# A change to a kernel

A Trainium2 kernel in raw Bass. Each change is traced through the code before it is run; then its result is given, and at the end why.

## The inputs

From the reference program:

~~~python
kernel_name = 'mk_vit_tower_cls_d1_tok_img768_r4_fd944c'
~~~

The reference program's inputs, by name, type and shape:

~~~text
x: float32 [16, 3, 96, 96]
cls_tok: float32 [1, 1, 192]
L0_tok_W: float32 [192, 3, 16, 16]
L0_tok_b: float32 [192]
L0_attn_W_q: float32 [192, 192]
L0_attn_W_k: float32 [192, 192]
L0_attn_W_v: float32 [192, 192]
L0_attn_W_o: float32 [192, 192]
L0_ffn_Wg: float32 [192, 8]
L0_ffn_bg: float32 [8]
L0_ffn_W1: float32 [8, 192, 768]
L0_ffn_b1: float32 [8, 768]
L0_ffn_W2: float32 [8, 768, 192]
L0_ffn_b2: float32 [8, 192]
~~~

## The kernel

This version passes the check below. Parts that the changes do not touch are left out, as marked.

~~~python
import concourse.bass as bass
from concourse import mybir
from contextlib import ExitStack, nullcontext
F32 = mybir.dt.float32
BF16 = mybir.dt.bfloat16
FP16 = mybir.dt.float16
F32R = mybir.dt.float32r
I32 = mybir.dt.int32
U32 = mybir.dt.uint32
ALU = mybir.AluOpType
ACT = mybir.ActivationFunctionType
AX = mybir.AxisListType
IMAGES = 16
SEQ = 37
GROUP = 3
TOK = GROUP * SEQ
N = IMAGES * SEQ
TILES = -(-N // TOK)
ROWS = [min(TOK, N - t * TOK) for t in range(TILES)]
D = 192
DA, DB = 128, D - 128
HEADS, HD = 12, 16
LH = 3
LD = LH * HD
HALF = 2 * LD
# ... lines 26 to 28 left out
E = 8
F = 768
FC = F // 128
EPS = 1e-5
BLK = 128
CAP = -(-N // BLK) * BLK
MAXB = CAP // BLK
SPARE = E * CAP
NB = (2 * N - E) // BLK + E
MINB = -(-2 * N // BLK)
C_TOK, C_GATE, C_IDX, C_X = 0, 1, 3, 3 + E
PAY = C_X + D
XIN = PAY + DB
# ... lines 42 to 61 stand in the diff
    n = mybir.dt.size(dt)
# ... lines 63 to 69 left out
        self.nc, self.at, self.end = nc, at, end
# ... lines 71 to 78 left out
def vit_block(nc, patches, w_tok, tok_rows, w_qkv, rope, packed_first, packed_rest, w1_a, w1_bb, w1_b, b1, w2,
              pad_rows, out):
    xs = nc.dram_tensor("dispatched", (SPARE + BLK, PAY), F32, kind="Internal").ap()
    ctx = ExitStack()
    with ctx:
        def sem(name):
            return ctx.enter_context(nc.semaphore(name))
        bank = [ctx.enter_context(nc.psum_tensor(f"bank{i}", [128, 512], F32)) for i in range(8)]
        slab = ctx.enter_context(nc.sbuf_tensor("slab", [128, (nc.sbuf_bytes_remaining - 64) // 4], F32))
        start = -(-(nc.sbuf_base - slab.shape[1] * 4) // 32) * 32
        top = nc.sbuf_base
        keep = Region(nc, start, top)
        first_pack = keep("first_pack", [128, words(FIRST_PARTS)])
        rest_pack = keep("rest_pack", [128, words(REST_PARTS)])
        def part(pack, parts, name):
            at = 0
            for other, (shape, dt) in parts.items():
                w = part_words(shape, dt)
                if other == name:
# ... lines 98 to 100 left out
                    flat = pack[0:shape[0], at:at + n * mybir.dt.size(dt) // 4]
                    return flat if dt == F32 else flat.bitcast(dt)
# ... lines 103 to 112 stand in the diff
        stats = keep("stats", [TOK, TILES, 6])
        mv = keep("mv", [TOK, TILES, 2])
# ... lines 115 to 120 stand in the diff
        hn2t = keep("hn2t", [HALF + 1, 2, 2, TOK])
        after_spent = keep.at
# ... lines 123 to 125 left out
        pay = keep("pay", [TOK, TILES, PAY])
# ... lines 127 to 129 left out
        gexp = keep("gexp", [TOK, TILES, 8])
        gsum = keep("gsum", [TOK, TILES])
        grec = keep("grec", [TOK, TILES])
# ... lines 133 to 140 stand in the diff
        table = keep("table", [128, NB])
        tablei = keep("tablei", [128, T_COLS], I32)
        spent = Region(nc, spent_at, after_spent)
        taken = spent("taken", [128, 3, BLK], F32R)
        y = spent("y", [BLK, 2, D])
        b1hi_sb = Region(nc, spent_at, after_spent)("b1hi_sb", [E, F], F32R)
        w_at = keep.at
# ... lines 148 to 167 stand in the diff
        y1 = moe("y1", [BLK, D])
# ... lines 169 to 174 stand in the diff
        qk = early("qk", [TOK, TILES, 2 * D])
        vp = early("vp", [TOK, TILES, QUADS, GROUP, PC])
        first = Region(nc, early.at, top)
# ... lines 178 to 182 left out
        second = Region(nc, early.at, first.at)
# ... lines 184 to 186 left out
        qs = second("qs", [HALF, 2, GROUP, LH, SEQ])
        ks = second("ks", [HALF, 2, 2, TOK])
# ... lines 189 to 194 stand in the diff
        ld_attn = sem("ld_attn")
# ... lines 196 to 202 left out
        hn_ready = sem("hn_ready")
# ... lines 204 to 213 left out
        qs_ready = sem("qs_ready")
        s_done = sem("s_done")
        less_ready = sem("less_ready")
# ... lines 217 to 227 left out
        gexp_ready = sem("gexp_ready")
        b2_split = sem("b2_split")
        chosen_ready = sem("chosen_ready")
        rank_done = sem("rank_done")
        row_ready = sem("row_ready")
        scattered = sem("scattered")
        out_first = sem("out_first")
        count_done = sem("count_done")
        table_ready = sem("table_ready")
# ... lines 237 to 245 left out
        b1_rows = sem("b1_rows")
        lo_dve = sem("lo_dve")
        lo_pool = sem("lo_pool")
        early_free = sem("early_free")
        xin_ld = [sem(f"xin_ld{b}") for b in range(2)]
        xt_done = sem("xt_done")
        xhi_ready = sem("xhi_ready")
        xlo_ready = sem("xlo_ready")
        gate_ready = sem("gate_ready")
# ... lines 255 to 261 left out
        y_ready = sem("y_ready")
# ... lines 263 to 269 stand in the diff
            return lambda b: engine.If(live > b) if b >= MINB else nullcontext()
        block = ctx.enter_context(nc.Block())
        @block.sync
        def _(sp):
# ... lines 274 to 303 left out
            sp.wait_ge(early_free, 1)
            for e in range(EARLY, E):
                load_raw(e)
# ... lines 307 to 324 stand in the diff
        def _(pool):
# ... lines 326 to 330 left out
            def split_w2(e):
                pool.wait_ge(w2_hi, e + 1)
                hl = we[:, e, W2_HL:WCOLS].rearrange("p (f c) -> p f c", c=2 * D)
                whole = raw[e][:, W2_HL:WCOLS].rearrange("p (f c) -> p f c", c=2 * D)
                nc.gpsimd.tensor_tensor(hl[:, :, D:2 * D], whole[:, :, D:2 * D], hl[:, :, 0:D], ALU.subtract)\
                    .then_inc(lo_pool, 1)
            def split_w1(e):
                pool.wait_ge(w1_hi, e + 1)
                nc.gpsimd.tensor_tensor(we[:, e, A_LO:A_LO + F], raw[e][:, A_LO:A_LO + F], we[:, e, A_HI:A_HI + F],
                                        ALU.subtract)
                nc.gpsimd.tensor_tensor(we[0:DB, e, B_LO:B_LO + F], raw[e][0:DB, B_LO:B_LO + F],
                                        we[0:DB, e, B_HI:B_HI + F], ALU.subtract).then_inc(lo_pool, 1)
            def bias_rows(e0, e1):
                if e1 > EARLY:
# ... lines 345 to 352 stand in the diff
                for j in range(2):
                    pool.indirect_dma_start(xs, bass.IndirectOffsetOnAxis(ap=rowu[0:n, t, j:j + 1], axis=0),
                                            pay[0:n, t, :], None).then_inc(scattered, 16)
            for s in range(2):
                pool.dma_start(out[N + s * BLK:N + s * BLK + BLK, :], pad_rows[:, s, C_X:PAY]).then_inc(added[s], 16)
# ... lines 358 to 364 left out
            for t in range(TILES):
                n = ROWS[t]
                pool.wait_ge(rope_ready, t + 1)
                nc.gpsimd.tensor_tensor(qk[0:n, t, :], ropec[0:n, t % 2, :], ropes[0:n, t % 2, :], ALU.add)\
                    .then_inc(qk_ready, 1)
            pool.wait_ge(b1_hi, 1)
            nc.gpsimd.tensor_tensor(b1lo_sb[:, :], b1raw_sb[:, :], b1hi_sb[:, :], ALU.subtract).then_inc(b1_lo, 1)
            pool.wait_ge(b1_lo, 1)
            bias_rows(0, EARLY)
            for t in range(TILES):
                if t < 3:
                    split_w1(t + 1)
                    root(t, 1)
                    split_w2(t + 1)
# ... lines 379 to 382 left out
                if t == 5:
                    split_w1(5)
                if t >= 3:
                    root(t, 1)
                    dispatch(t - 3)
# ... lines 388 to 393 stand in the diff
            ends_at = [pool.value_load(tablei[0:1, T_END + s:T_END + s + 1], min_val=16 * (MINB // 2),
                                       max_val=8 * NB2 + 16) for s in range(2)]
# ... lines 396 to 408 left out
        def _(pe):
# ... lines 410 to 445 left out
            def fill(bk, times):
                for _ in range(times):
                    mm(bank[bk][:, 0:4 * 128], identh_sb[0:TOK, :],
                       onesh_sb[:, :].unsqueeze(1).to_broadcast([TOK, 4, 128]), start=True, stop=True)
# ... lines 450 to 470 left out
            def scores(t):
# ... lines 472 to 487 left out
                last.then_inc(s_done, 1)
            def probs_t(t):
                n = ROWS[t]
                if t >= 1:
# ... lines 492 to 497 stand in the diff
                last.then_inc(pt_done, 1)
            def values(t):
                n = ROWS[t]
                ni = n // SEQ
                if t == 0:
                    pe.wait_ge(ones_ready, 1)
                    pe.wait_ge(v_ready, TILES)
# ... lines 505 to 510 stand in the diff
                    last = mm(o[:, 0:ni, q % 2, :], pt[0:n, q, :], vp[0:n, t, q, 0:ni, :], start=True, stop=True)
                    if q % 2 == 1:
                        last.then_inc(pv_done, 1)
            def attended_t(t):
                ni = ROWS[t] // SEQ
                if t >= 1:
# ... lines 517 to 522 stand in the diff
                        c = f * TOK + SEQ * i
                        last = mm(bank[7][0:HALF, c:c + SEQ], am[:, f, i, :, :].rearrange("p g d -> p (g d)"), pick_sb[:, :],
                                  start=True, stop=True)
                last.then_inc(aot_done, 1)
            def out_project(t):
                n, b = ROWS[t], t % 2
                o = bank[7][0:n, 2 * TOK:2 * TOK + D]
                pe.wait_ge(aot_copied, t + 1)
                mm(o, ident_sb[0:n, 0:n], h[0:n, t, :], start=True, stop=False)
                for f in range(2):
                    last = mm(o, aot[:, b, f, 0:n], wo_sb[:, f, :], start=False, stop=(f == 1))
                last.then_inc(wo_done, 1)
            def gates_t(t):
                n = ROWS[t]
                pe.wait_ge(hn_ready, TILES + t + 1)
                if t >= 1:
                    pe.wait_ge(chosen_ready, t)
                tr(bank[5][0:HALF, 0:n], pay[0:n, t, C_X:C_X + HALF], ident_sb[0:n, 0:n])
                tr(bank[5][0:HALF, TOK:TOK + n], pay[0:n, t, C_X + HALF:PAY], ident_sb[0:n, 0:n])\
                    .then_inc(hnt_done, 1)
            def logits(t):
                n, b = ROWS[t], t % 2
                pe.wait_ge(hnt_copied, TILES + t + 1)
                if t == 0:
                    pe.wait_ge(ones_row, 1)
                    mm(bank[5][0:TOK, IO:IO + E], onesh_sb[0:1, 0:TOK], iota_sb, start=True, stop=True)
                o = bank[5][0:n, LG:LG + E]
                mm(o, hn2t[0:HALF, b, 0, 0:n], wg_sb[0:HALF, 0, :], start=True, stop=False)
                mm(o, hn2t[:, b, 1, 0:n], wg_sb[:, 1, :], start=False, stop=True).then_inc(lg_done, 1)
            def ranks(t):
# ... lines 553 to 572 stand in the diff
                    gates_t(i - 2)
                if i + 1 < TILES:
                    qk_t(i + 1)
                if i >= 1:
# ... lines 577 to 604 stand in the diff
                    if b >= 1:
                        pe.wait_ge(gelu_done, 2 * b - 1 + hf)
                    parts = ((xahi, A_HI), (xalo, A_HI), (xahi, A_LO), (xb1, B_HI), (xb2, B_LO))
                    for i, (x, c) in enumerate(parts):
                        rows = x.shape[0]
# ... lines 610 to 612 left out
            def hidden_t(b):
                for q, (f0, f1) in enumerate(((0, 4), (4, FC))):
                    pe.wait_ge(gelu_done, 2 * b + 2)
                    if b >= 1:
                        pe.wait_ge(htlo_ready, 2 * b - 1 + q)
                    for f in range(f0, f1):
                        last = tr(bank[3 + q][:, (f - f0) * 128:(f - f0) * 128 + 128], hid[:, f * 128:f * 128 + 128],
                                  ident_sb[:, :])
                    last.then_inc(ht_done, 1)
            def layer2(b, expert):
# ... lines 623 to 625 left out
                for f in range(FC):
# ... lines 627 to 629 left out
                    w = we[:, bass.ds(expert, 1), c:c + 2 * D].rearrange("p e c -> p (e c)")
# ... lines 631 to 653 stand in the diff
                    if b + 1 < NB:
# ... lines 655 to 662 left out
        def _(act):
# ... lines 664 to 679 left out
            def round_w1(e):
                act.wait_ge(w_raw[e], 64)
                fn(we[:, e, A_HI:A_HI + F], raw[e][:, A_LO:A_LO + F], ACT.Copy)
                fn(we[:, e, B_HI:B_HI + F], raw[e][:, B_HI:B_HI + F], ACT.Copy).then_inc(w1_hi, 1)
            def round_w2(e):
                act.wait_ge(w_raw[e], 64)
                hl = we[:, e, W2_HL:WCOLS].rearrange("p (f c) -> p f c", c=2 * D)
                whole = raw[e][:, W2_HL:WCOLS].rearrange("p (f c) -> p f c", c=2 * D)
                fn(hl[:, :, 0:D], whole[:, :, D:2 * D], ACT.Copy).then_inc(w2_hi, 1)
# ... lines 689 to 738 left out
            def copy_second(t):
# ... lines 740 to 742 left out
                    act.wait_ge(lg_done, t - 1)
# ... lines 744 to 749 stand in the diff
                fn(gexp[0:n, t, :], gmax[0:n, t, :], ACT.Exp, bias=gneg[0:n, t:t + 1],
                   accum_out=gsum[0:n, t:t + 1]).then_inc(gexp_ready, 1)
            copy_k(0)
            v_parts(TILES - 1)
            for i in range(TILES + 2):
# ... lines 755 to 764 left out
                if i < TILES:
# ... lines 766 to 791 stand in the diff
                    act.wait_ge(ht_done, 2 * b + q + 1)
                    if b >= 1:
                        act.wait_ge(l2_done, b)
                    fn(hthi[:, f0:f1, :], bank[3 + q][:, 0:(f1 - f0) * 128].rearrange("p (f s) -> p f s", s=128),
                       ACT.Copy).then_inc(hthi_ready, 1)
            def output_cross(b):
                act.wait_ge(l2_done, b + 1)
                act.wait_ge(gate_ready, b + 1)
                if b >= 1:
                    act.wait_ge(y_ready, b)
# ... lines 802 to 812 stand in the diff
                        with used(b + 1):
# ... lines 814 to 819 left out
        def _(dve):
            v = nc.vector
            steps = [0]
            def step(ins):
                steps[0] += 1
                ins.then_inc(dve_step, 1)
                dve.wait_ge(dve_step, steps[0])
# ... lines 827 to 831 left out
            def norm_apply(t, rnd):
# ... lines 833 to 835 left out
                if rnd == 0:
                    v.tensor_scalar(hn[0:n, t, :], h[0:n, t, :], mv[0:n, t, 0:1], rstd[0:n, c], ALU.subtract,
                                    ALU.mult).then_inc(hn_ready, 1)
# ... lines 839 to 844 stand in the diff
                v.tensor_tensor(we[:, e, A_LO:A_LO + F], raw[e][:, A_LO:A_LO + F], we[:, e, A_HI:A_HI + F],
                                ALU.subtract)
            def split_w1b(e):
                v.tensor_tensor(we[0:DB, e, B_LO:B_LO + F], raw[e][0:DB, B_LO:B_LO + F],
                                we[0:DB, e, B_HI:B_HI + F], ALU.subtract).then_inc(lo_dve, 1)
            def split_w1(e):
                split_w1a(e)
                split_w1b(e)
            for t in range(TILES + 1):
                if t < TILES:
# ... lines 855 to 858 left out
                    v.tensor_tensor(h[0:n, t, :], bank[t][0:n, 0:D], tokrows_sb[0:n, :], ALU.add).then_inc(h_copied, 1)
                    dve.wait_ge(h_copied, t + 1)
# ... lines 861 to 872 stand in the diff
                                       in1=b2_sb[:, :], op0=ALU.mult, op1=ALU.add).then_inc(b2_split, 1)
# ... lines 874 to 943 left out
            def choose(t):
# ... lines 945 to 949 left out
                v.tensor_reduce(gneg[0:n, t:t + 1], lg, AX.X, ALU.max, negate=True).then_inc(gneg_ready, 1)
                dve.wait_ge(gneg_ready, t + 1)
                step(v.max_index(idx, gmax[0:n, t, :], lg))
                v.tensor_tensor(chosen[0:n, t, :, :], bank[5][0:n, IO:IO + E].unsqueeze(1).to_broadcast([n, 2, E]),
# ... lines 954 to 968 stand in the diff
# ... lines 969 to 974 left out
            for i in range(TILES + 1):
# ... lines 976 to 981 left out
                if i == 0:
                    split_w1b(0)
# ... lines 984 to 1027 stand in the diff
            step(v.tensor_tensor(same[:, 1:NB], same[:, 1:NB], blockids_sb[:, NB2 + NB + 1:NB2 + 2 * NB], ALU.mult))
            v.tensor_tensor(tablei[:, T_TURN + 1:T_TURN + NB], blockids_sb[:, NB2 + 1:NB2 + NB], same[:, 1:NB],
# ... lines 1030 to 1047 stand in the diff
                                            op0=ALU.is_equal, op1=ALU.mult))
                v.tensor_tensor(gblk[:, b:b + 1], gsel[:, b % 2, 0:1], gsel[:, b % 2, 1:2], ALU.add)\
                    .then_inc(gate_ready, 1)
            def hidden_low(b):
                for q, (f0, f1) in enumerate(((0, 4), (4, FC))):
                    dve.wait_ge(hthi_ready, 2 * b + q + 1)
                    v.tensor_tensor(htlo[:, f0:f1, :],
                                    bank[3 + q][:, 0:(f1 - f0) * 128].rearrange("p (f s) -> p f s", s=128),
                                    hthi[:, f0:f1, :], ALU.subtract).then_inc(htlo_ready, 1)
            def output(b):
                dve.wait_ge(y1_ready, b + 1)
                if b >= 2:
# ... lines 1060 to 1071 stand in the diff
                        with used(b + 2):
# ... lines 1073 to 1078 left out
    rows = []
# ... lines 1080 to 1085 left out
    return np.ascontiguousarray(np.concatenate(rows, axis=1)).view(np.float32)
def constants(w_o, w_g, b_g, b2):
# ... lines 1088 to 1104 left out
    first = {"ident": np.eye(128), "image": img[:, None] == np.arange(GROUP)[None, :]}
    rest = {
# ... lines 1107 to 1110 left out
        "pick": key[None, :] == pos[:, None],
# ... lines 1112 to 1122 stand in the diff
        "expert_ids": np.concatenate([np.repeat([0.0, -1.0, 0.0], [E, E, 128 - 2 * E])[:, None], np.zeros((128, 1)),
# ... lines 1124 to 1138 left out
    x, cls_tok, wt, bt, wq, wk, wv, wo, wg, bg, w1, b1, w2, b2 = a
# ... lines 1140 to 1173 left out
~~~

## The check

Each version is built for the chip and then run in the instruction-level simulator with its race detector on. The run must end, and the outputs must be finite and agree with the reference within bounds. A version can fail by a data race, a semaphore race, a deadlock, NaN or inf, wrong values, a read of memory that it has not written, or a refusal by the build. The simulator fills memory that was never written with NaN and refuses most reads of bytes that still belong to an earlier tile. The race detector takes semaphore waits and drains, with what follows from them, as order. Queue order serves between TensorE's matmuls and transposes, except in the row-tile case below; on another engine it does not order a compute instruction's write after an earlier compute instruction's read, whatever the distance. It also counts as data races, when nothing orders them, two engines on one PSUM bank and 32-partition quadrant, reads included; two matmuls from different row tiles of one tiling mode into one bank and quadrant; and two Pool instructions in which different Q7 cores both read or both write the same 16 partitions, the cores being counted from each operand's start partition. A wait on an engine's compute instruction covers its earlier compute instructions. Most reads of SBUF or PSUM bytes last written under another tensor's name are refused, padding included.

## Change 1, to the kernel above

~~~diff
--- before.py
+++ after.py
@@ -42,20 +42,22 @@
 A_HI, A_LO, B_HI, B_LO, W2_HL = 0, F, 2 * F, 3 * F, 4 * F
 WCOLS = 4 * F + FC * 2 * D
 EARLY = 6
+GB = 2
 LG, IO, RK = 2 * TOK, 2 * TOK + E, 2 * TOK
 PC = LD + 1
-FILL_TABLE = 20
+FILL_PROBS, FILL_VALUES, FILL_ATTENDED, FILL_FIRST = 1, 1, 2, 6
 WPARTS = 3
 FH = F // 2
 NB2 = NB + NB % 2
-T_EXP, T_ROW, T_TURN, T_LIVE, T_END, T_COLS = 0, NB, 2 * NB, 3 * NB, 3 * NB + 1, 3 * NB + 3
+T_EXP, T_ROW, T_TURN, T_LIVE, T_END, T_NEED, T_COLS = 0, NB, 2 * NB, 3 * NB, 3 * NB + 1, 3 * NB + 3, 3 * NB + 4
 FIRST_PARTS = {"ident": ((128, 128), F32), "image": ((TOK, GROUP), F32)}
 REST_PARTS = {
     "ident_half": ((128, 128), BF16), "mask": ((TOK, SEQ + 1), BF16), "head_mask": ((HALF, LH), F32),
     "quad_mask": ((HALF, 2), F32), "pick": ((TOK, SEQ), F32), "w_o": ((HALF, 2, D), F32),
     "w_g": ((HALF + 1, 2, E), F32), "iota": ((1, E), BF16), "before": ((TOK, TOK + 1), BF16),
     "ones_half": ((TOK, 128), BF16), "tok_ids": ((TOK, TILES), U32), "row_base": ((1, E), BF16),
-    "steps": ((128, MAXB), F32), "lower8": ((128, E, E), F32), "block_ids": ((128, NB2 + 2 * NB), F32),
+    "steps": ((128, E, MAXB + GB), F32), "slots": ((TOK, GB, BLK), FP16), "rest_base": ((128, E), F32),
+    "row_ids": ((128, NB - GB), F32), "lower8": ((128, E, E), F32), "block_ids": ((128, NB2 + 2 * NB), F32),
     "b2": ((128, D), F32), "expert_ids": ((128, 2 + BLK), F32),
 }
 def part_words(shape, dt):
@@ -103,10 +105,12 @@
                 at += w
         ident_sb, image_sb = (part(first_pack, FIRST_PARTS, k) for k in FIRST_PARTS)
         (identh_sb, mask_sb, headmask_sb, quadmask_sb, pick_sb, wo_sb, wg_sb, iota_sb, before_sb, onesh_sb, tokids_sb,
-         rowbase_sb, steps_sb, lower8_sb, blockids_sb, b2_sb, expertids_sb) = \
+         rowbase_sb, steps_sb, slots_sb, restbase_sb, rowids_sb, lower8_sb, blockids_sb, b2_sb, expertids_sb) = \
             (part(rest_pack, REST_PARTS, k) for k in REST_PARTS)
         wo_sb = wo_sb.rearrange("p (f c) -> p f c", f=2)
         wg_sb = wg_sb.rearrange("p (f c) -> p f c", f=2)
+        steps_sb = steps_sb.rearrange("p (a b) -> p a b", a=E)
+        slots_sb = slots_sb.rearrange("p (a b) -> p a b", a=GB)
         lower8_sb = lower8_sb.rearrange("p (a b) -> p a b", a=E)
         b1lo_sb = keep("b1lo_sb", [E, F], F32R)
         h = keep("h", [TOK, TILES, D])
@@ -115,6 +119,7 @@
         veps = keep("veps", [TOK, TILES])
         rstd = keep("rstd", [TOK, TILES])
         nhalf = keep("nhalf", [128, 1])
+        minus = keep("minus", [128, 1])
         preload = keep("preload", [128, 1])
         spent_at = keep.at
         aot = keep("aot", [HALF, 2, 2, TOK])
@@ -133,8 +138,7 @@
         chosen = keep("chosen", [TOK, TILES, 2, E], BF16)
         b2hi_sb = keep("b2hi_sb", [128, D], F32R)
         b2hl_sb = keep("b2hl_sb", [128, D], F32R)
-        rowsel = keep("rowsel", [TOK, 2, 2, E])
-        rowf = keep("rowf", [TOK, TILES, 2])
+        rowsum = keep("rowsum", [TOK, TILES, GB])
         rowu = keep("rowu", [TOK, TILES, 2], U32)
         blocks = keep("blocks", [128, E])
         ends = keep("ends", [128, E])
@@ -148,20 +152,18 @@
         we = Region(nc, w_at, top)("we", [128, E, WCOLS], F32R)
         raw = [Region(nc, w_at + e * WCOLS * 4, top)(f"raw{e}", [128, WCOLS], F32) for e in range(E)]
         moe = Region(nc, w_at + E * WCOLS * 4, top)
+        scratch = Region(nc, moe.at, top)
         xin = moe("xin", [BLK, 2, XIN])
+        over = scratch("over", [128, E, MAXB + GB])
+        blocks8 = scratch("blocks8", [128, E, E])
+        passed = scratch("passed", [128, 2, NB - GB, E])
+        rest = scratch("rest", [128, E])
+        tmp_nb = scratch("tmp_nb", [128, 2, NB - GB])
+        assert scratch.at <= moe.at
         xahi = moe("xahi", [DA, BLK], F32R)
         xalo = moe("xalo", [DA, BLK], F32R)
         xb1 = moe("xb1", [128, BLK], F32R)
         xb2 = moe("xb2", [DB + 2, BLK], F32R)
-        scratch = Region(nc, moe.at, top)
-        over = scratch("over", [128, E, MAXB])
-        blocks8 = scratch("blocks8", [128, E, E])
-        passed = scratch("passed", [128, 2, NB, E])
-        rest = scratch("rest", [128, E])
-        same = scratch("same", [128, NB])
-        inuse = scratch("inuse", [128, NB2])
-        finals = scratch("finals", [128, 2])
-        tmp_nb = scratch("tmp_nb", [128, 2, NB])
         hid = moe("hid", [BLK, F])
         hthi = moe("hthi", [128, FC, BLK], F32R)
         htlo = moe("htlo", [128, FC, BLK], F32R)
@@ -169,6 +171,10 @@
         gsel = moe("gsel", [BLK, 2, 2])
         gblk = moe("gblk", [BLK, NB])
         tokblk = moe("tokblk", [BLK, NB], U32)
+        xgate = moe("xgate", [BLK, GB, C_IDX + 2])
+        same = moe("same", [128, NB])
+        inuse = moe("inuse", [128, NB2])
+        finals = moe("finals", [128, 2])
         early = Region(nc, w_at + EARLY * WCOLS * 4, top)
         wqkv_sb = early("wqkv_sb", [HALF, 2, 3 * D])
         rope_sb = early("rope_sb", [TOK, 2, D])
@@ -189,6 +195,11 @@
         probs = second("probs", [TOK, QUADS, TOK])
         pt = second("pt", [TOK, QUADS, TOK])
         am = second("am", [TOK, 2, GROUP, 2, LD])
+        xdup = second("xdup", [TOK, TILES, 2 * DB])
+        place = Region(nc, max(second.at, first.at), top)
+        place.at = second.at
+        place_oneh = place("oneh", [TOK, TILES, GB * BLK])
+        oneh = place_oneh
         ld_x = [sem(f"ld_x{t}") for t in range(TILES)]
         ld_w = [sem(f"ld_w{c}") for c in range(WPARTS)]
         ld_embed = sem("ld_embed")
@@ -263,7 +274,18 @@
         added = [sem(f"added{b}") for b in range(2)]
         turns_ready = sem("turns_ready")
         fixed = sem("fixed")
+        xg_ld = sem("xg_ld")
+        late_low = sem("late_low")
+        taken_first = sem("taken_first")
+        gathered = sem("gathered")
+        oneh_ready = sem("oneh_ready")
+        xdup_ready = sem("xdup_ready")
+        pool_step = sem("pool_step")
+        gated = sem("gated")
         dve_step = sem("dve_step")
+        def columns_of(b):
+            at, m = (b * BLK, GB * BLK) if b < GB else (0, BLK)
+            return slice(at, at + BLK), slice(m + at, m + at + BLK)
         def blocks_in_use(engine):
             engine.wait_ge(table_ready, 1)
             live = engine.value_load(tablei[0:1, T_LIVE:T_LIVE + 1], min_val=MINB, max_val=NB)
@@ -307,18 +329,22 @@
             for t in range(TILES - 2, TILES):
                 store_h(t)
             def load_block(b):
+                u = b - GB
                 row = sp.value_load(tablei[0:1, T_ROW + b:T_ROW + b + 1], min_val=0, max_val=SPARE)
-                if b >= 2:
-                    sp.wait_ge(xt_done, b - 1)
+                if u >= 2:
+                    sp.wait_ge(xt_done, u - 1)
                     sp.wait_ge(gate_ready, b - 1)
-                sp.dma_start(xin[:, b % 2, 0:PAY], xs[bass.ds(row, BLK), :]).then_inc(xin_ld[b % 2], 16)
-                sp.dma_start(xin[:, b % 2, PAY:XIN], xs[bass.ds(row, BLK), C_X + DA:PAY]).then_inc(xin_ld[b % 2], 16)
+                sp.dma_start(xin[:, u % 2, 0:PAY], xs[bass.ds(row, BLK), :]).then_inc(xin_ld[u % 2], 16)
+                sp.dma_start(xin[:, u % 2, PAY:XIN], xs[bass.ds(row, BLK), C_X + DA:PAY]).then_inc(xin_ld[u % 2], 16)
+            sp.wait_ge(table_ready, 1)
             sp.wait_ge(scattered, 32 * TILES)
-            sp.wait_ge(table_ready, 1)
-            load_block(0)
-            load_block(1)
+            load_block(GB)
+            for g in range(GB):
+                at = 1 + g * CAP
+                sp.dma_start(xgate[:, g, :], xs[at:at + BLK, 0:C_IDX + 2]).then_inc(xg_ld, 16)
+            load_block(GB + 1)
             used = blocks_in_use(sp)
-            for b in range(2, NB):
+            for b in range(GB + 2, NB):
                 with used(b):
                     load_block(b)
         @block.gpsimd
@@ -345,8 +371,18 @@
                     pool.wait_ge(early_free, 1)
                 pool.dma_start(we[DB:DB + 1, e0:e1, B_LO:B_LO + F], b1[e0:e1, :]).then_inc(b1_rows, 16)
                 pool.dma_start(we[DB + 1:DB + 2, e0:e1, B_LO:B_LO + F], b1lo_sb[e0:e1, :]).then_inc(b1_rows, 16)
+            def gates(t):
+                n = ROWS[t]
+                pool.wait_ge(gexp_ready, t + 1)
+                nc.gpsimd.tensor_tensor(grec[0:n, t:t + 1], gsum[0:n, t:t + 1], minus[0:n, :], ALU.pow)\
+                    .then_inc(pool_step, 1)
+                pool.wait_ge(pool_step, t + 1)
+                nc.gpsimd.tensor_tensor(pay[0:n, t, C_GATE:C_GATE + 2], gexp[0:n, t, 0:2],
+                                        grec[0:n, t:t + 1].to_broadcast([n, 2]), ALU.mult).then_inc(gated, 1)
             def dispatch(t):
                 n = ROWS[t]
+                gates(t)
+                pool.wait_ge(gated, t + 1)
                 pool.wait_ge(row_ready, t + 1)
                 if t == 0:
                     pool.wait_ge(padded, 32)
@@ -388,6 +424,7 @@
             bias_rows(EARLY, E)
             for t in range(TILES - 3, TILES):
                 dispatch(t)
+            split_w2(EARLY - 1)
             pool.wait_ge(out_first, 16 * TILES)
             used = blocks_in_use(pool)
             pool.wait_ge(turns_ready, 1)
@@ -492,6 +529,7 @@
                     pe.wait_ge(pt_copied, t)
                 else:
                     pe.wait_ge(v_ready, TILES - 1)
+                fill(2, 4 if t == 0 else FILL_PROBS)
                 pe.wait_ge(p_ready, t + 1)
                 for q in range(QUADS):
                     last = tr(bank[2][0:n, TOK * q:TOK * q + TOK], probs[:, q, 0:n], ident_sb[0:TOK, 0:TOK])
@@ -505,6 +543,7 @@
                     pe.wait_ge(hnt_copied, TILES)
                 else:
                     pe.wait_ge(am_ready, 2 * t)
+                fill(3, FILL_VALUES)
                 pe.wait_ge(pt_copied, t + 1)
                 for q in range(QUADS):
                     o = bank[3 + q // 2][0:TOK, 0:2 * GROUP * PC].rearrange("p (i g c) -> p i g c", g=2, c=PC)
@@ -517,6 +556,7 @@
                     pe.wait_ge(h2_ready, t)
                 else:
                     pe.wait_ge(rope_ready, TILES)
+                fill(7, FILL_ATTENDED)
                 for f in range(2):
                     pe.wait_ge(am_ready, 2 * t + f + 1)
                     for i in range(ni):
@@ -553,20 +593,35 @@
                 n = ROWS[t]
                 pe.wait_ge(chosen_ready, t + 1)
                 pe.wait_ge(ks_ready, min(TILES, t + 5))
-                if t >= 1:
+                if 1 <= t < TILES - 1:
                     pe.wait_ge(row_ready, t)
-                o = bank[1][0:n, RK:RK + E]
+                if t == TILES - 1:
+                    pe.wait_ge(qs_ready, TILES)
+                o = bank[1 if t < TILES - 1 else 6][0:n, RK:RK + E]
                 for j in range(2):
                     mm(o, before_sb[0:n, 0:n], chosen[0:n, t, j, :], start=(j == 0), stop=False)
                     for u in range(t):
                         mm(o, onesh_sb[0:ROWS[u], 0:n], chosen[0:ROWS[u], u, j, :], start=False, stop=False)
                 mm(o, onesh_sb[0:1, 0:n], rowbase_sb, start=False, stop=True).then_inc(rank_done, 1)
+            def gather(t):
+                n = ROWS[t]
+                m = GB * BLK
+                if t == 0:
+                    pe.wait_ge(less_ready, TILES)
+                    mm(bank[0][:, 0:2 * m], onesh_sb[:, :], before_sb[:, TOK:TOK + 1].to_broadcast([TOK, 2 * m]),
+                       start=True, stop=False)
+                pe.wait_ge(oneh_ready, t + 1)
+                pe.wait_ge(xdup_ready, t + 1)
+                mm(bank[0][:, 0:m], pay[0:n, t, C_X:C_X + DA], oneh[0:n, t, :], start=False, stop=False)
+                last = mm(bank[0][:, m:2 * m], xdup[0:n, t, :], oneh[0:n, t, :], start=False, stop=(t == TILES - 1))
+                if t == TILES - 1:
+                    last.then_inc(gathered, 1)
             pe.wait_ge(ld_rest, 16)
+            fill(0, 3)
             qk_t(0)
             project(TILES - 1)
-            for i in range(TILES + 1):
-                if i < TILES:
-                    scores(i)
+            for i in range(TILES):
+                scores(i)
                 if i >= 1:
                     attended_t(i - 1)
                 if i >= 2:
@@ -577,28 +632,37 @@
                     out_project(i - 1)
                 if i >= 2:
                     logits(i - 2)
-                if i < TILES:
-                    probs_t(i)
+                probs_t(i)
                 if i >= 3:
                     ranks(i - 3)
-                if i < TILES:
-                    values(i)
+                values(i)
+            attended_t(TILES - 1)
+            gates_t(TILES - 2)
+            ranks(TILES - 3)
+            gather(0)
+            out_project(TILES - 1)
+            logits(TILES - 2)
+            gather(1)
+            gather(2)
+            gates_t(TILES - 1)
             ranks(TILES - 2)
-            gates_t(TILES - 1)
+            gather(3)
             logits(TILES - 1)
             ranks(TILES - 1)
+            gather(4)
+            gather(5)
             for t in range(TILES):
                 for j in range(2):
-                    last = mm(bank[0][:, 0:E], onesh_sb[0:ROWS[t], :], chosen[0:ROWS[t], t, j, :],
+                    last = mm(bank[5][:, 0:E], onesh_sb[0:ROWS[t], :], chosen[0:ROWS[t], t, j, :],
                               start=(t == 0 and j == 0), stop=(t == TILES - 1 and j == 1))
             last.then_inc(count_done, 1)
-            pe.wait_ge(table_ready, 1)
+            fill(3, FILL_FIRST)
             def block_t(b):
-                pe.wait_ge(xin_ld[b % 2], 32 * (b // 2 + 1))
-                if b >= 1:
-                    pe.wait_ge(xlo_ready, b)
-                tr(bank[0][:, 0:BLK], xin[:, b % 2, C_X:C_X + DA], ident_sb[:, :])
-                tr(bank[0][:, BLK:2 * BLK], xin[:, b % 2, C_X + DA:XIN], ident_sb[:, :]).then_inc(xt_done, 1)
+                u = b - GB
+                pe.wait_ge(xin_ld[u % 2], 32 * (u // 2 + 1))
+                pe.wait_ge(xlo_ready, b)
+                tr(bank[0][:, 0:BLK], xin[:, u % 2, C_X:C_X + DA], ident_sb[:, :])
+                tr(bank[0][:, BLK:2 * BLK], xin[:, u % 2, C_X + DA:XIN], ident_sb[:, :]).then_inc(xt_done, 1)
             def layer1(b, expert):
                 pe.wait_ge(xlo_ready, b + 1)
                 for hf in range(2):
@@ -631,23 +695,38 @@
                     mm(o[:, 0:2 * D], hthi[:, f, :], w, start=(f == 0), stop=False)
                     w = we[:, bass.ds(expert, 1), c:c + D].rearrange("p e c -> p (e c)")
                     mm(o[:, 0:D], htlo[:, f, :], w, start=False, stop=False)
-                pe.wait_ge(gate_ready, b + 1)
+                if b < GB:
+                    pe.wait_ge(taken_first, b + 1)
+                else:
+                    pe.wait_ge(gate_ready, b + 1)
                 mm(o[:, 0:D], taken[:, b % 3, :], b2hl_sb[:, :], start=False, stop=True).then_inc(l2_done, 1)
             def expert_of(b):
                 return pe.value_load(tablei[0:1, T_EXP + b:T_EXP + b + 1], min_val=0, max_val=E - 1)
-            fill(3, FILL_TABLE)
-            pe.wait_ge(scattered, 32 * TILES)
             pe.wait_ge(early_free, 1)
-            block_t(0)
-            pe.wait_ge(lo_dve, 7)
-            pe.wait_ge(lo_pool, 9)
+            pe.wait_ge(lo_dve, 2)
+            pe.wait_ge(lo_pool, 2)
+            pe.wait_ge(b1_rows, 32)
+            pe.wait_ge(b2_split, 1)
+            layer1(0, 0)
+            for b in range(GB):
+                hidden_t(b)
+                if b + 1 < GB:
+                    layer1(b + 1, b + 1)
+                else:
+                    block_t(GB)
+                layer2(b, b)
+            pe.wait_ge(table_ready, 1)
+            pe.wait_ge(lo_dve, 4)
+            pe.wait_ge(lo_pool, 10)
             pe.wait_ge(b1_rows, 64)
-            pe.wait_ge(b2_split, 1)
-            expert = expert_of(0)
-            layer1(0, expert)
-            block_t(1)
+            expert = expert_of(GB)
+            need = pe.value_load(tablei[0:1, T_NEED:T_NEED + 1], min_val=1, max_val=2)
+            pe.wait_ge(late_low, need)
+            layer1(GB, expert)
+            block_t(GB + 1)
+            pe.wait_ge(late_low, 2)
             used = blocks_in_use(pe)
-            for b in range(NB):
+            for b in range(GB, NB):
                 following = expert_of(b + 1) if b + 1 < NB else None
                 with used(b):
                     hidden_t(b)
@@ -744,6 +823,11 @@
                 fn(hn2t[0:HALF, b, :, 0:n],
                    bank[5][0:HALF, 0:2 * TOK].rearrange("p (f s) -> p f s", s=TOK)[:, :, 0:n], ACT.Copy)\
                     .then_inc(hnt_copied, 1)
+            def duplicate(t):
+                n = ROWS[t]
+                act.wait_ge(hn_ready, TILES + t + 1)
+                fn(xdup[0:n, t, :].rearrange("p (a c) -> p a c", a=2),
+                   pay[0:n, t, C_X + DA:PAY].unsqueeze(1).to_broadcast([n, 2, DB]), ACT.Copy).then_inc(xdup_ready, 1)
             def gate_exp(t):
                 n = ROWS[t]
                 act.wait_ge(gneg_ready, t + 1)
@@ -766,26 +850,26 @@
                     turned(i)
                 if i >= 2:
                     gate_exp(i - 2)
+                    duplicate(i - 2)
                 if i + 1 < EARLY:
                     round_w1(i + 1)
                     round_w2(i + 1)
-            for e in range(EARLY, E):
-                round_w2(e)
-                round_w1(e)
             def tokens_high(b):
-                act.wait_ge(xt_done, b + 1)
+                if b < GB:
+                    act.wait_ge(gathered, 1)
+                else:
+                    act.wait_ge(xt_done, b - GB + 1)
                 if b >= 1:
                     act.wait_ge(l1_done, 2 * b)
-                fn(xahi[:, :], bank[0][:, 0:BLK], ACT.Copy)
-                fn(xb1[:, :], bank[0][:, BLK:2 * BLK], ACT.Copy)
-                fn(xb2[0:DB, :], bank[0][0:DB, BLK:2 * BLK], ACT.Copy).then_inc(xhi_ready, 1)
+                xa, xb = columns_of(b)
+                fn(xahi[:, :], bank[0][:, xa], ACT.Copy)
+                fn(xb1[:, :], bank[0][:, xb], ACT.Copy)
+                fn(xb2[0:DB, :], bank[0][0:DB, xb], ACT.Copy).then_inc(xhi_ready, 1)
             def gelu(b, halves=(0, 1)):
                 for hf in halves:
                     act.wait_ge(l1_done, 2 * b + hf + 1)
                     if b >= 1:
                         act.wait_ge(ht_done, 2 * b)
-                    else:
-                        act.wait_ge(table_ready, 1)
                     fn(hid[:, hf * FH:hf * FH + FH], bank[1 + hf][:, 0:FH], ACT.Gelu).then_inc(gelu_done, 1)
             def hidden_high(b):
                 for q, (f0, f1) in enumerate(((0, 4), (4, FC))):
@@ -802,11 +886,24 @@
                 fn(y1[:, :], bank[6 + b % 2][:, D:2 * D], ACT.Copy, scale=gblk[:, b:b + 1]).then_inc(y1_ready, 1)
             fn(preload[:, :], nhalf[:, :], ACT.Gelu)
             tokens_high(0)
+            round_w2(EARLY)
             gelu(0, (0,))
             tokens_high(1)
             gelu(0, (1,))
+            hidden_high(0)
+            round_w1(EARLY)
+            gelu(1)
+            hidden_high(1)
+            tokens_high(2)
+            for e in range(EARLY + 1, E):
+                round_w1(e)
+                round_w2(e)
+            for b in range(GB):
+                output_cross(b)
+            gelu(GB)
+            tokens_high(GB + 1)
             used = blocks_in_use(act)
-            for b in range(NB):
+            for b in range(GB, NB):
                 with used(b):
                     hidden_high(b)
                     if b + 1 < NB:
@@ -839,6 +936,7 @@
                     return
                 v.tensor_scalar(pay[0:n, t, C_X:PAY], bank[7][0:n, 2 * TOK:2 * TOK + D], mv[0:n, t, 0:1], rstd[0:n, c], ALU.subtract,
                                 ALU.mult).then_inc(hn_ready, 1)
+            v.memset(minus[:, :], -1.0)
             v.memset(nhalf[:, :], -0.5).then_inc(fixed, 1)
             def split_w1a(e):
                 dve.wait_ge(w1_hi, e + 1)
@@ -861,12 +959,12 @@
                     norm_stats(t, h[0:n, t, :])
                 if t >= 1:
                     norm_apply(t - 1, 0)
-            def split_w2(e):
+            def split_w2(e, signals=lo_dve):
                 dve.wait_ge(w2_hi, e + 1)
                 hl = we[:, e, W2_HL:WCOLS].rearrange("p (f c) -> p f c", c=2 * D)
                 whole = raw[e][:, W2_HL:WCOLS].rearrange("p (f c) -> p f c", c=2 * D)
                 v.tensor_tensor(hl[:, :, D:2 * D], whole[:, :, D:2 * D], hl[:, :, 0:D], ALU.subtract)\
-                    .then_inc(lo_dve, 1)
+                    .then_inc(signals, 1)
             def split_b2():
                 dve.wait_ge(b2_hi, 1)
                 v.scalar_tensor_tensor(out=b2hl_sb[:, :], in0=b2hi_sb[:, :].bitcast(F32), scalar=expertids_sb[:, 0:1],
@@ -954,15 +1052,21 @@
                                 idx[:, 0:2].unsqueeze(2).to_broadcast([n, 2, E]), ALU.is_equal)\
                     .then_inc(chosen_ready, 1)
             def rows(t):
-                n, b = ROWS[t], t % 2
-                dve.wait_ge(gexp_ready, t + 1)
-                step(v.reciprocal(grec[0:n, t:t + 1], gsum[0:n, t:t + 1]))
-                v.tensor_scalar(pay[0:n, t, C_GATE:C_GATE + 2], gexp[0:n, t, 0:2], grec[0:n, t:t + 1], None, ALU.mult)
+                n = ROWS[t]
+                bk = bank[1 if t < TILES - 1 else 6]
+                rowsel = bk[0:n, RK + E:RK + 3 * E].rearrange("p (j e) -> p j e", e=E)
                 dve.wait_ge(rank_done, t + 1)
-                step(v.tensor_tensor(rowsel[0:n, b, :, :], chosen[0:n, t, :, :],
-                                     bank[1][0:n, RK:RK + E].unsqueeze(1).to_broadcast([n, 2, E]), ALU.mult))
-                step(v.tensor_reduce(rowf[0:n, t, :], rowsel[0:n, b, :, :], AX.X, ALU.add))
-                v.tensor_copy(rowu[0:n, t, :], rowf[0:n, t, :]).then_inc(row_ready, 1)
+                step(v.tensor_tensor(rowsel, chosen[0:n, t, :, :],
+                                     bk[0:n, RK:RK + E].unsqueeze(1).to_broadcast([n, 2, E]), ALU.mult))
+                v.tensor_reduce(rowsum[0:n, t, :], rowsel[:, :, 0:GB].rearrange("p j g -> p g j"), AX.X, ALU.add)
+                with nc.allow_low_precision("row numbers are whole and small"):
+                    v.tensor_reduce(rowu[0:n, t, :], rowsel, AX.X, ALU.add).then_inc(row_ready, 1)
+            def onehot(t):
+                n = ROWS[t]
+                dve.wait_ge(row_ready, t + 1)
+                v.tensor_tensor(oneh[0:n, t, :].rearrange("p (g s) -> p g s", g=GB), slots_sb[0:n, :, :],
+                                rowsum[0:n, t, :].unsqueeze(2).to_broadcast([n, GB, BLK]), ALU.is_equal)\
+                    .then_inc(oneh_ready, 1)
             dve.wait_ge(ld_rope, 16)
             rope(0)
             rope(1)
@@ -984,44 +1088,63 @@
                     split_b2()
                     dve.wait_ge(b1_lo, 1)
                     v.memset(hn2t[HALF:HALF + 1, :, 1, :], 1.0).then_inc(ones_row, 1)
-                    v.tensor_copy(pay[:, :, C_TOK].bitcast(U32), tokids_sb)
+                    v.tensor_copy(pay[:, :, C_TOK].bitcast(U32), tokids_sb).then_inc(late_low, 1)
                 if i == 1:
                     split_w2(0)
                 if i == TILES:
+                    onehot(0)
+                    onehot(1)
                     dve.wait_ge(aot_done, TILES)
                     v.memset(xb2[DB:DB + 2, :].bitcast(F32), 1.0).then_inc(early_free, 1)
+                    onehot(2)
                 if i >= 1:
                     second_stats(i - 1)
                 if i >= 2:
                     choose(i - 2)
-                if i >= 3:
+                if i >= 3 and i < TILES:
                     rows(i - 3)
                 if i >= 1:
                     norm_apply(i - 1, 1)
+            rows(TILES - 3)
+            onehot(TILES - 3)
             rows(TILES - 2)
-            split_w2(EARLY - 1)
             choose(TILES - 1)
+            onehot(TILES - 2)
             rows(TILES - 1)
+            onehot(TILES - 1)
+            for g in range(GB):
+                v.tensor_scalar(taken[:, g, :], expertids_sb[:, 2:2 + BLK], float(g), None, ALU.is_equal)\
+                    .then_inc(taken_first, 1)
+            v.tensor_copy(table[:, 0:GB], blockids_sb[:, 0:GB])
+            def tokens_low(b):
+                xa, xb = columns_of(b)
+                dve.wait_ge(xhi_ready, b + 1)
+                v.tensor_tensor(xalo[:, :], bank[0][:, xa], xahi[:, :], ALU.subtract)
+                v.tensor_tensor(xb1[DB:128, :], bank[0][DB:128, xb], xb1[DB:128, :], ALU.subtract)\
+                    .then_inc(xlo_ready, 1)
+            tokens_low(0)
             dve.wait_ge(count_done, 1)
-            step(v.tensor_tensor(over[:, :, :], bank[0][:, 0:E].unsqueeze(2).to_broadcast([128, E, MAXB]),
-                                 steps_sb[:, :].unsqueeze(1).to_broadcast([128, E, MAXB]), ALU.is_gt))
+            step(v.tensor_tensor(over[:, :, :], bank[5][:, 0:E].unsqueeze(2).to_broadcast([128, E, MAXB + GB]),
+                                 steps_sb, ALU.is_gt))
             step(v.tensor_reduce(blocks[:, :], over[:, :, :], AX.X, ALU.add))
-            v.tensor_scalar(rest[:, :], blocks[:, :], -float(BLK), float(CAP), ALU.mult, ALU.add)
+            v.scalar_tensor_tensor(out=rest[:, :], in0=blocks[:, :], scalar=-float(BLK), in1=restbase_sb, op0=ALU.mult,
+                                   op1=ALU.add)
             step(v.tensor_tensor(blocks8[:, :, :], lower8_sb[:, :, :],
                                  blocks[:, :].unsqueeze(1).to_broadcast([128, E, E]), ALU.mult))
             step(v.tensor_reduce(ends[:, :], blocks8[:, :, :], AX.X, ALU.add))
-            step(v.tensor_tensor(passed[:, 0, :, :], blockids_sb[:, 0:NB].unsqueeze(2).to_broadcast([128, NB, E]),
-                                 ends[:, :].unsqueeze(1).to_broadcast([128, NB, E]), ALU.is_ge))
+            step(v.tensor_tensor(passed[:, 0, :, :], blockids_sb[:, GB:NB].unsqueeze(2).to_broadcast([128, NB - GB, E]),
+                                 ends[:, :].unsqueeze(1).to_broadcast([128, NB - GB, E]), ALU.is_ge))
             step(v.tensor_tensor(passed[:, 1, :, :], passed[:, 0, :, :],
-                                 rest[:, :].unsqueeze(1).to_broadcast([128, NB, E]), ALU.mult))
+                                 rest[:, :].unsqueeze(1).to_broadcast([128, NB - GB, E]), ALU.mult))
             step(v.tensor_reduce(tmp_nb[:, :, :], passed[:, :, :, :], AX.X, ALU.add))
-            step(v.scalar_tensor_tensor(out=tmp_nb[:, 1, :], in0=blockids_sb[:, 0:NB], scalar=float(BLK),
-                                        in1=tmp_nb[:, 1, :], op0=ALU.mult, op1=ALU.add))
-            v.tensor_scalar(table[:, :], tmp_nb[:, 0, :], float(E - 1), None, ALU.min)
+            step(v.tensor_tensor(tmp_nb[:, 1, :], rowids_sb, tmp_nb[:, 1, :], ALU.add))
+            v.tensor_scalar(table[:, GB:NB], tmp_nb[:, 0, :], float(E - 1), None, ALU.min)
             v.tensor_copy(tablei[:, T_LIVE:T_LIVE + 1], ends[:, E - 1:E])
-            v.tensor_scalar(tablei[:, T_EXP:T_EXP + NB], tmp_nb[:, 0, :], float(E - 1), None, ALU.min)
-            v.tensor_scalar(tablei[:, T_ROW:T_ROW + NB], tmp_nb[:, 1, :], float(SPARE), None, ALU.min)\
+            v.tensor_scalar(tablei[:, T_NEED:T_NEED + 1], tmp_nb[:, 0, 0:1], float(E - 1), 1.0, ALU.is_ge, ALU.add)
+            v.tensor_scalar(tablei[:, T_EXP + GB:T_EXP + NB], tmp_nb[:, 0, :], float(E - 1), None, ALU.min)
+            v.tensor_scalar(tablei[:, T_ROW + GB:T_ROW + NB], tmp_nb[:, 1, :], float(SPARE), None, ALU.min)\
                 .then_inc(table_ready, 1)
+            tokens_low(1)
             dve.wait_ge(table_ready, 1)
             v.tensor_scalar(inuse[:, :], blockids_sb[:, 0:NB2], ends[:, E - 1:E], None, ALU.is_lt)
             step(v.tensor_tensor(same[:, 1:NB], table[:, 1:NB], table[:, 0:NB - 1], ALU.is_equal))
@@ -1030,18 +1153,16 @@
                             ALU.subtract)
             step(v.tensor_reduce(finals[:, :], inuse[:, :].rearrange("p (c s) -> p s c", s=2), AX.X, ALU.add))
             v.tensor_scalar(tablei[:, T_END:T_END + 2], finals[:, :], 16.0, 16.0, ALU.mult, ALU.add).then_inc(turns_ready, 1)
-            for e in range(EARLY, E):
-                split_w1(e)
-                split_w2(e)
-            def tokens_low(b):
-                dve.wait_ge(xhi_ready, b + 1)
-                v.tensor_tensor(xalo[:, :], bank[0][:, 0:BLK], xahi[:, :], ALU.subtract)
-                v.tensor_tensor(xb1[DB:128, :], bank[0][DB:128, BLK:2 * BLK], xb1[DB:128, :], ALU.subtract)\
-                    .then_inc(xlo_ready, 1)
             def block_gates(b):
-                x = xin[:, b % 2, :]
-                dve.wait_ge(xin_ld[b % 2], 32 * (b // 2 + 1))
-                v.tensor_scalar(taken[:, b % 3, :], expertids_sb[:, 2:2 + BLK], table[:, b:b + 1], None, ALU.is_equal)
+                if b < GB:
+                    x = xgate[:, b, :]
+                    dve.wait_ge(xg_ld, 16 * GB)
+                else:
+                    u = b - GB
+                    x = xin[:, u % 2, :]
+                    dve.wait_ge(xin_ld[u % 2], 32 * (u // 2 + 1))
+                    v.tensor_scalar(taken[:, b % 3, :], expertids_sb[:, 2:2 + BLK], table[:, b:b + 1], None,
+                                    ALU.is_equal)
                 v.tensor_copy(tokblk[:, b:b + 1], x[:, C_TOK:C_TOK + 1].bitcast(U32))
                 step(v.scalar_tensor_tensor(out=gsel[:, b % 2, :], in0=x[:, C_IDX:C_IDX + 2].bitcast(U32),
                                             scalar=table[:, b:b + 1], in1=x[:, C_GATE:C_GATE + 2],
@@ -1060,12 +1181,23 @@
                     dve.wait_ge(added[b % 2], 16 * (b // 2 + 1))
                 v.scalar_tensor_tensor(out=y[:, b % 2, :], in0=bank[6 + b % 2][:, 0:D], scalar=gblk[:, b:b + 1],
                                        in1=y1[:, :], op0=ALU.mult, op1=ALU.add).then_inc(y_ready, 1)
-            block_gates(0)
-            tokens_low(0)
-            block_gates(1)
-            tokens_low(1)
+            split_w2(EARLY)
+            hidden_low(0)
+            split_w1(EARLY)
+            hidden_low(1)
+            tokens_low(GB)
+            for b in range(GB + 1):
+                block_gates(b)
+            for e in range(EARLY + 1, E):
+                split_w1a(e)
+                split_w1b(e)
+                split_w2(e, late_low)
+            for b in range(GB):
+                output(b)
+            block_gates(GB + 1)
+            tokens_low(GB + 1)
             used = blocks_in_use(dve)
-            for b in range(NB):
+            for b in range(GB, NB):
                 with used(b):
                     hidden_low(b)
                     if b + 2 < NB:
@@ -1112,11 +1244,16 @@
         "w_o": w_o.T.reshape(2, HALF, D).transpose(1, 0, 2),
         "w_g": wg,
         "iota": np.arange(E)[None, :],
-        "before": np.arange(TOK)[:, None] < np.arange(TOK)[None, :],
+        "before": np.arange(TOK)[:, None] <= np.arange(TOK)[None, :],
         "ones_half": np.ones((TOK, 128)),
         "tok_ids": np.arange(TILES)[None, :] * TOK + np.arange(TOK)[:, None],
         "row_base": CAP * np.arange(E)[None, :],
-        "steps": np.tile(BLK * np.arange(MAXB), (128, 1)),
+        "steps": np.tile(np.array([[-1] * (GB if e == 0 else 0)
+                                   + [BLK * k for k in range(e < GB, MAXB)]
+                                   + [1e9] * (GB + (e < GB) - (GB if e == 0 else 0)) for e in range(E)])[None], (128, 1, 1)),
+        "slots": np.tile((1 + CAP * np.arange(GB)[:, None] + np.arange(BLK)[None, :])[None], (TOK, 1, 1)),
+        "rest_base": np.tile(CAP + BLK * GB * (np.arange(E) == 0) - BLK * (np.arange(E) == GB - 1), (128, 1)),
+        "row_ids": np.tile(1 + BLK * np.arange(1, NB - GB + 1), (128, 1)),
         "lower8": np.tile(np.tril(np.ones((E, E)))[None], (128, 1, 1)),
         "block_ids": np.tile(np.concatenate([np.arange(NB2), turn, np.full(NB, 16)]), (128, 1)),
         "b2": np.concatenate([b2, b2, np.zeros((128 - 2 * E, D), b2.dtype)]),
~~~

### Trace

1. Hunks in order.
- Constants: `GB = 2`, fill counts, `T_NEED`. The packed `steps` grows, and `slots` (FP16), `rest_base` and `row_ids` are new.
- SBUF: `minus` and `rowsum` added, `rowsel` and `rowf` removed. `scratch` moves onto `xin`. `xgate`, `same`, `inuse` and `finals` sit at the end of `moe`; `xdup` comes last in `second`, and `oneh` after it.
- Semaphores: `xg_ld`, `late_low`, `taken_first`, `gathered`, `oneh_ready`, `xdup_ready`, `pool_step`, `gated`.
- SP: `load_block` counts from `u = b - GB`; two `xgate` loads. Pool: `gates(t)`, and a late `split_w2(5)`.
- PE: fills in banks 0, 2, 3 and 7; the last ranks in bank 6; `gather` in bank 0; counts in bank 5; blocks 0 and 1 run on experts 0 and 1 ahead of PE's wait for the table.
- ACT: `duplicate`, reordered rounding. DVE: `rows` with `rowsel` in PSUM, `onehot`, new table arithmetic, reordered splits.
- Host: `before` becomes `<=`.

2. Row numbers. TOK=111, TILES=6, CAP=640, MAXB=5, NB=17, MINB=10. With `<=` ranks start at 1, so expert e owns rows 640e+1 onwards. An unchosen expert gives 0, and `slots` starts at 1, so 0 never matches. Slots reach 768, exact in FP16. Row bases reach 4480=35·128, exact in BF16.

3. Does the table still name the right rows? Expert 0's `steps` are [-1,-1,128,256,384,512,1e9], giving 2+x0 blocks. Expert 1 has no zero step and gives x1. Block 2 starts at 1+128, expert 0's second block. After expert 0, `rest` is 640+256-128(2+x0)=640-128x0, and block 2+x0 lands on 1+640+128. After expert 1 it lands on 1+1280. Every `steps` row has 7 entries. The last possible read is 4993..5120, inside SPARE+BLK=5248.

4. Gather. The first matmul multiplies ones by `before_sb[:, TOK:TOK+1]`, the 112th column of a 111-column constant. The padding code is left out; zero is its evident meaning. It covers all 512 columns with `start=True`, and the later matmuls accumulate in disjoint halves. Only the second half receives a final `stop`; the Trainium skill's PSUM page states that the last flag has no observable effect. `xdup` doubles the last 64 features, filling partitions 64–127 for `xb1`.

5. Could `xdup` or `oneh` be overwritten? raw6 and raw7 span 43008 bytes from the start of `early`. The visible `early` tensors take 29472 and the visible part of `second` ahead of `xdup` 10296 before rounding up to 32 bytes; three lines of `second` are left out. `xin` to `xb2` occupy 43008..47200, and `xb2` is memset at `early_free`, before the last gathers. The final offset cannot be formed, so no overlap is established. Writes to `xahi`, `hid` and later tensors follow `gathered`; `over` follows `count_done`, after all gathers on PE. `xin` is loaded only after `table_ready`, which closes the scratch overlay.

6. Waits at the tail. PE runs ranks(3), gather(0), out_project(5), logits(4), gather(1), gather(2), gates_t(5), ranks(4), gather(3), logits(5), ranks(5), gather(4), gather(5). DVE does onehot(0..2) at i=6 (rows 0–2 were done at i=3..5), then choose(4), norm_apply(5), rows(3), onehot(3), rows(4), choose(5), onehot(4), rows(5), onehot(5). choose(5) needs logits(5), which follows gather(3), which needs onehot(3): earlier on DVE. No cycle.

7. `rowsel` in PSUM: F32, one PSUM input per DVE instruction, so the operands are legal. `row_ready` now sits on the last reduce reading it, and ranks(1..4) wait for it before rewriting bank 1. ranks(5) uses bank 6 after `qs_ready`. layer2(0) writes bank 6 only after gather(5), which waited `oneh_ready` 6, and onehot(5) follows `row_ready` 6. Bank 5 counts follow `chosen_ready` 6.

8. Pool gates. `pow` of [n,1] operands in SBUF; `minus` is memset before the `nhalf` instruction that signals `fixed`. Pool's `fixed` wait is in left-out lines. `pool_step` and `gated` order the two instructions and the scatter.

9. First blocks. layer1(0,0) waits `lo_dve` 2 (expert 0, both splits), `lo_pool` 2 (expert 1), `b1_rows` 32. layer1(1) needs `xlo_ready` 2, from tokens_low(1), which needs tokens_high(1) after `l1_done` 2. block_t(2) waits `xlo_ready` 2 before overwriting bank 0. Expert 6 finishes `lo_dve` at 4; experts 1–5 bring `lo_pool` to 10. `late_low` is 1 from the token ids and 2 after expert 7, and `need` is 2 exactly when block 2 uses expert 7.

10. Early block cycle check. ACT does gelu(1), hidden_high(1), tokens_high(2), the expert 7 rounds, then output_cross(0). DVE does hidden_low(1), tokens_low(2), block_gates(0..2), the expert 7 splits, then output(0). Each wait points backwards. `xin` reload b=4 waits `xt_done` 1 and `gate_ready` 3. `taken` slot 0 is rewritten by block 3 after output(0), which implies `l2_done` 1. `taken_first` overwrites `aot` bytes only after `rank_done` 6, past the last out_project.

11. Fills. The bank 3 fill comes after `am_ready` 2t. The bank 2 fill comes after `v_ready` at t = 0 and after `pt_copied` from t = 1 on. `fill(7, ...)` in attended_t(t) comes after `h2_ready` t but ahead of `am_ready` 2t+1. DVE's norm_apply(t-1,1) reads bank 7; is that covered by `h2_ready` or only by the later `am_ready`? The increment of `h2_ready` is left out. It is the explicit bank guard there, yet the skill page on PSUM counts any overlap of two engines in a bank and quadrant as a collision. `fill(0, 3)` has the same kind of open question about earlier readers of bank 0. Neither is shown to fail.

12. Space. The kept tensors grow by roughly 0.9 KB. The full total cannot be formed.

13. Weighing. The arithmetic, slots and semaphore counts close. The riskiest new access is `fill(7, FILL_ATTENDED)`, closed only if `pe.wait_ge(h2_ready, t)` covers the last reader of bank 7. A pass is forecast; a PSUM race is the main alternative.

Verdict before the run: it passes the check (chance of passing: 66 in 100).

### Result

The version failed with a semaphore race.

~~~text
SemaphoreRace: PE (I-1551) waits for semaphore $168 b1_rows >= 32, which can be met by Pool (I-584) (incremented it to 16), Pool (I-585) (incremented it to 32) and also by Pool (I-659) (incremented it to 48), Pool (I-660) (incremented it to 64): on hardware the wait may pass after either.
~~~

## Trying a fix

The message says that PE I-1551 waits for `b1_rows` >= 32. Pool I-584 and I-585 raise it to 16 and 32, and I-659 and I-660 to 48 and 64. The first pair are the DMAs of `bias_rows(0, EARLY)`, the second those of `bias_rows(EARLY, E)`. The second call waits only for `early_free`, so its completions are ordered neither after PE's wait nor after the first pair's. They may supply the 32 while rows of experts 0 to 5 have not landed. Change 1 set this off by adding `pe.wait_ge(b1_rows, 32)` before `layer1(0, 0)`. The second pair must be issued after the first has landed. A Pool wait for 32 in the existing branch supplies that and keeps both PE counts. No other printed wait shows the slip: `xg_ld` is awaited in full, and `lo_pool` and `late_low` each rise on one compute engine.

~~~diff
--- before.py
+++ after.py
@@ -369,4 +369,5 @@
             def bias_rows(e0, e1):
                 if e1 > EARLY:
+                    pool.wait_ge(b1_rows, 32)
                     pool.wait_ge(early_free, 1)
                 pool.dma_start(we[DB:DB + 1, e0:e1, B_LO:B_LO + F], b1[e0:e1, :]).then_inc(b1_rows, 16)
~~~

The increments to 48 and 64 now follow those to 16 and 32, so PE's wait for 32 can only be met by the first pair; its later wait for 64 still takes all four. Pool waits on DMAs that it issued itself earlier, so no cycle arises, and no space or count changes. The remaining risk is a fault hidden behind this one, chiefly a PSUM race at `fill(7, FILL_ATTENDED)`. A pass is more likely. Chance of passing: 74 in 100.

The patched version passed the check.

The pass confirms that ordering the second pair after the first clears the race; the patched version was not run on a chip. The patch cures the fault. It gives up any overlap of the two pairs and holds Pool's later `dispatch` calls behind the first pair. "The second pair must be issued after the first has landed" is too strong: issue after PE's wait, or a semaphore of its own, would also serve.

## Why change 1 failed

The rule is that, among DMAs that share a semaphore, an increment which a wait for at least a count did not count is safe only when it is ordered after that wait or after the increments that the wait counted. The Trainium skill's DMA page gives the ground: DMAs in flight that share a semaphore can fill one another's count, and their queue does not order their completion. Before the change PE waited only for the full total, which needs every increment.

A chip is exposed too: `layer1(0, 0)` could read bias rows of `we` that have not landed. The long head start of the first pair makes that unlikely; not run.

The trace in hindsight. Step 9 failed. It listed "`b1_rows` 32" without listing every increment of that semaphore. The old full wait and the two printed calls of `bias_rows` show that there are more than the count needs. Asking what keeps the later ones back would have exposed the race.

Step 13's "semaphore counts close" is false for the same reason. Other partial counts of step 9, such as `lo_dve` 2 and `lo_pool` 2, differ: each of those semaphores is raised by compute instructions of a single engine, DVE or Pool, and the patched version passes with them.

Step 11's questions about `fill(7, FILL_ATTENDED)` and `fill(0, 3)` did not produce this failure. The patched version keeps those lines, and the check accepts them there. Step 12's 0.9 KB leaves out the removed `rowsel` and `rowf`: by the printed shapes the kept tensors grow by about 0.7 KB net, which has no part in this failure.

To carry over. When a change adds a wait for part of a semaphore's total, list every instruction that increments it, DMAs included, and check that the later ones are ordered after the wait or after the increments that it counts. A wait for the full total that was sound does not make a smaller count on the same semaphore sound.
